# A change to a kernel

A Trainium2 kernel in raw Bass. Each change is traced through the code before it is run; then its result is given, and at the end why.

## The inputs

From the reference program:

~~~python
kernel_name = 'mk_prb_d1_jaxref_r4_8826d1'
_drawn_inputs = setup_inputs
def setup_inputs(seed: int=0):
    np.random.seed(seed)
    _w = jnp.asarray
    def _L0_attn_setup():
        import jax, jax.numpy as jnp
        import numpy as np
        DT_RANK = 64
        D_STATE = 16
        DIM_INNER = 256
        IN_FEATURES = 256
        def _combine(c1, c2):
            a1, b1 = c1
            a2, b2 = c2
            return (a1 * a2, a2 * b1 + b2)
        key = jax.random.key(seed)
        ks = jax.random.split(key, 4)
        B, L = (4, 512)
        x = jax.random.normal(ks[0], (B, L, IN_FEATURES), dtype=jnp.float32)
        W_deltaBC = jax.random.normal(ks[1], (DT_RANK + 2 * D_STATE, IN_FEATURES), dtype=jnp.float32) / np.sqrt(IN_FEATURES)
        W_dt = jax.random.normal(ks[2], (DIM_INNER, DT_RANK), dtype=jnp.float32) / np.sqrt(DT_RANK)
        b_dt = jax.random.normal(ks[3], (DIM_INNER,), dtype=jnp.float32) * 0.01
        A_log = jnp.log(jnp.tile(jnp.arange(1, D_STATE + 1, dtype=jnp.float32), (DIM_INNER, 1)))
        D_param = jnp.ones((DIM_INNER,), dtype=jnp.float32)
        return {'x': x, 'W_deltaBC': W_deltaBC, 'W_dt': W_dt, 'b_dt': b_dt, 'A_log': A_log, 'D_param': D_param}
    _L0_attn_in = _L0_attn_setup()
    def _L0_ffn_setup():
        import jax, jax.numpy as jnp
        import numpy as np
        B, S, H, E, K, F = (4, 512, 256, 8, 128, 1024)
        key = jax.random.key(seed)
        k0, k1, k2, k3 = jax.random.split(key, 4)
        sc = lambda d: 1.0 / np.sqrt(d).astype(np.float32)
        return {'x': jax.random.normal(k0, (B, S, H), jnp.float32), 'Wg': jax.random.normal(k1, (E, H), jnp.float32) * sc(H), 'W1': jax.random.normal(k2, (E, H, F), jnp.float32) * sc(H), 'b1': jnp.zeros((E, F), jnp.float32), 'W2': jax.random.normal(k3, (E, F, H), jnp.float32) * sc(F), 'b2': jnp.zeros((E, H), jnp.float32)}
    _L0_ffn_in = _L0_ffn_setup()
    _d = {'L0_attn_x': _L0_attn_in['x'], 'L0_attn_W_deltaBC': _L0_attn_in['W_deltaBC'], 'L0_attn_W_dt': _L0_attn_in['W_dt'], 'L0_attn_b_dt': _L0_attn_in['b_dt'], 'L0_attn_A_log': _L0_attn_in['A_log'], 'L0_attn_D_param': _L0_attn_in['D_param'], 'L0_ffn_Wg': _L0_ffn_in['Wg'], 'L0_ffn_W1': _L0_ffn_in['W1'], 'L0_ffn_b1': _L0_ffn_in['b1'], 'L0_ffn_W2': _L0_ffn_in['W2'], 'L0_ffn_b2': _L0_ffn_in['b2']}
    _x0 = _d['L0_attn_x']
    _d['L0_attn_x'] = jax.random.normal(jax.random.fold_in(jax.random.key(seed), 1), (32, 512, 256), dtype=_x0.dtype)
    del _x0
    return _d
def setup_inputs(seed=0):
    import zlib
    import numpy as np
    out = dict(_drawn_inputs(seed))
    spreads = {'L0_attn_D_param': (1.0, 0.2), 'L0_ffn_b1': (0.0, 0.8), 'L0_ffn_b2': (0.0, 0.764)}
    factors = {'L0_attn_b_dt': 8.0}
    for name, (base, spread) in spreads.items():
        noise = np.random.default_rng([zlib.crc32(name.encode()), seed]).standard_normal(out[name].shape)
        drawn = base * np.exp(spread * noise) if base else spread * noise
        out[name] = jnp.asarray(drawn.astype(out[name].dtype))
    for name, factor in factors.items():
        out[name] = (out[name] * factor).astype(out[name].dtype)
    return out
~~~

## The kernel

This version passes the check below. Parts that the changes do not touch are left out, as marked.

~~~python
import numpy as np
import concourse.bass as bass
from concourse import mybir
from contextlib import ExitStack
F32 = mybir.dt.float32
BF16 = mybir.dt.bfloat16
F32R = mybir.dt.float32r
U32 = mybir.dt.uint32
I32 = mybir.dt.int32
ALU = mybir.AluOpType
ACT = mybir.ActivationFunctionType
AX = mybir.AxisListType
P = 128
NB, T, D = 32, 512, 256
R, N = 64, 16
E, K, F = 8, 128, 1024
TC, HC, FC = T // P, D // P, F // P
BC = R + 2 * N
HALF = NB // 2
UB = 2
UT = UB * K
SLOTS = 4
STEPS = N // SLOTS
BODY = 4
BU = BODY * SLOTS
NJ = NB // BODY
NU = NB * SLOTS
LATE = 6
W1_PARTS = 4
EPS = 1e-5
GATE = 4
ROWS = 2 * GATE
EARLY = tuple(range(HALF + ROWS + 2, NB + 3)) + (NB + 4, NB + 6)
LEAD = len(EARLY)
def wait(eng, sem, value):
    if not (isinstance(value, int) and value <= 0):
        eng.wait_ge(sem, value)
def there(index, count):
    return not isinstance(index, int) or 0 <= index < count
def build(nc, x, wdbc, wdt, bdt, alog, dpar, wg, w1, b1, w2, b2, out):
    ctx = ExitStack()
    with ctx:
        def sb(name, shape, dt=F32):
            return ctx.enter_context(nc.sbuf_tensor(name, shape, dt))
        def bank(name):
            return ctx.enter_context(nc.psum_tensor(name, [P, 512], F32))
        def sem(name):
            return ctx.enter_context(nc.semaphore(name))
        xn_rows = nc.dram_tensor("xn_rows", [NB * T, D], F32, kind="Internal").ap()
        xn_cols = nc.dram_tensor("xn_cols", [NB, P, HC, T], F32, kind="Internal").ap()
# ... lines 51 to 76 left out
        decay = sb("decay", [P, 2, STEPS, HC, T])
        xnt = sb("xnt", [P, 2, HC, T])
        delta = sb("delta", [P, 2, HC, T])
        du = sb("du", [P, 2, HC, T])
# ... lines 81 to 95 left out
        hid = sb("hid", [P, 2, FC, UT])
        og = sb("og", [P, 2, UB, D])
# ... lines 98 to 106 left out
        at = [0]
        def small(*shape):
            n = int(np.prod(shape))
            at[0] += n
            t = hflat[:, at[0] - n:at[0]]
            return t.rearrange("p (a b) -> p a b", a=shape[0]) if len(shape) == 2 else t.rearrange(
                "p (a b c) -> p a b c", a=shape[0], b=shape[1])
# ... lines 114 to 118 left out
        wg_wide = small(HC * GATE, GATE * E)
        lgt = small(1, T)[0:GATE * E, 0]
        work = prod[:, 0, :, :]
        vals, idx_f = small(2, K), small(2, K)
        idx_u = small(2, K).bitcast(U32)
        row_i = sb("row_i", [P, 2], I32)
        row_f = sb("row_f", [P, 2])
        b2_f = prod[0:E, 1, 0, 0:D]
        b2_hi, b2_mid, b2_lo = (prod[0:E, 1, 1, i * D // 2:(i + 1) * D // 2].bitcast(BF16) for i in range(3))
        bank_b, bank_c = bank("bank_b"), bank("bank_c")
        bank_o = bank("bank_o")
        bank_t = bank("bank_t")
        bank_x = ctx.enter_context(nc.psum_tensor("bank_x", [P, HC * T], F32))
        bank_l = [bank("bank_l0"), bank("bank_l1")]
        tr_banks = bank_l + [bank_x[:, 0:T], bank_x[:, T:2 * T]]
        params_in = sem("params_in")
        b1_in = sem("b1_in")
        ident_made = sem("ident_made")
        pick_made = sem("pick_made")
# ... lines 138 to 159 left out
        lgt_done = sem("lgt_done")
# ... lines 161 to 171 left out
        picks_done = sem("picks_done")
# ... lines 173 to 191 left out
        bx_done = sem("bx_done")
        scan_done = sem("scan_done")
# ... lines 194 to 210 left out
        gelu_done = sem("gelu_done")
        down_done = sem("down_done")
        og_done = sem("og_done")
        scattered = sem("scattered")
        turn = {name: sem(f"turn_{name}") for name in ("sp", "pool", "dve", "pe")}
        def both(emit, count):
            def run(eng):
                emit(0)
                with eng.Fori(1, count - 1) as i:
                    emit(i)
                emit(count - 1)
                emit(count)
            return run
# ... lines 224 to 226 left out
            def held(sem, value):
                wait(sp, sem, value)
                if not isinstance(value, int):
                    sp.sem_inc(turn["sp"], 1)
            def load_w1(e, hc, ge):
                held(w1_lo_done, ge * W1_PARTS + hc * (W1_PARTS // 2))
                sp.dma_start(w1_raw[:], w1_tiles[e][:, hc]).then_inc(w1_in, 16)
            def load_w2(e, par, free):
                held(down_done, free)
                sp.dma_start(w2_sb[:, par], w2_tiles[e]).then_inc(w2_in[par], 16)
            def rows(q):
                for r in range(ROWS):
                    b = q * ROWS + r
                    if isinstance(q, int) and b == HALF + ROWS:
                        load_w1(0, 0, 0)
                    if there(b, NB):
                        held(xn_done, q * ROWS + r - 3)
                        sp.dma_start(xin[:, r % 4], x_tiles[b]).then_inc(x_in[r % 4], 16)
                    if there(b - 4, NB):
                        held(xnt_done, b * 2 - 6)
                        sp.dma_start(xn_cols[b - 4], xtr[:, r % 2]).then_inc(cols_out[r % 2], 16)
# ... lines 248 to 257 left out
            def residual(part):
                rows = slice(part * UB, part * UB + UB)
                sp.dma_start(out[rows], x[rows]).then_inc(resid_out[part * UB // HALF], 16)
            for part in range(4):
                residual(part)
            def move_parts(nb, par, used):
                held(hi_done, nb)
                held(c_ready, used)
                sp.dma_start(bcs[0:32, par], bc_hi[64:96, :]).then_inc(hi_moved, 16)
                held(mid_done, nb)
                sp.dma_start(bcs[32:64, par], bc_mid[64:96, :]).then_inc(mid_moved, 16)
# ... lines 269 to 271 left out
            def main(j):
                for m in range(BODY):
                    b = j * BODY + m
                    if not there(b, NB):
                        continue
                    if there(b + 2, NB):
                        held(du_done, b + 1)
                        held(skip_done, b + 1)
                        held(bc_proj, b + 1)
                        sp.dma_start(xnt[:, m % 2], xn_cols[b + 2]).then_inc(xnt_in[m % 2], 16)
                    if there(j * 2 + m // 2 + 1, NJ * 2):
                        load_w1((j * 2 + m // 2 + 1) % E, m % 2, j * 2 + m // 2 + 1)
                    if isinstance(j, int) and j == 0:
                        for part in (0, 1):
                            residual(HALF // UB + 2 * m + part)
                    if m == 0:
                        load_w2((j * 2 + 1) % E, 1, j * BU)
                    if m == 2 and there(j + 1, NJ):
                        load_w2((j * 2 + 2) % E, 0, j * BU + BU // 2)
                    if there(b + 1, NB):
                        move_parts(b + 2, (m + 1) % 2, b * N)
# ... lines 293 to 296 left out
        def _(pool):
# ... lines 298 to 309 left out
            def split_w1(ge, par, hc, piece):
                pool.wait_ge(w1_hi_done, ge * HC + hc + 1)
                w = F * HC // W1_PARTS
                cols = slice(piece * w, (piece + 1) * w)
                nc.gpsimd.tensor_tensor(w1_lo[:, par, hc, cols], w1_raw[:, cols], w1_hi[:, par, hc, cols].bitcast(F32),
                                        ALU.subtract).then_inc(w1_lo_done, 1)
# ... lines 316 to 331 left out
            def stage_idx(m, col):
                nc.gpsimd.tensor_copy(idx_st[:, m], idx_all[:, bass.ds(col, 8)]).then_inc(idx_staged, 1)
            def gather(k, sl, m, passes, ga_free):
                wait(pool, ex_tr, ga_free)
                pool.wait_ge(idx_staged, passes)
                pool.sem_inc(turn["pool"], 1)
                for i in range(UB):
                    pool.indirect_dma_start(
                        out=ex[:, k % 2, i], out_offset=None, in_=xn_rows,
                        in_offset=bass.IndirectOffsetOnAxis(ap=idx_st[:, m, 2 * sl + i:2 * sl + i + 1], axis=0),
                    ).then_inc(gathered[k % 2], 16)
            def take_delta(nb, par):
                pool.wait_ge(sp_step, nb * 2)
                nc.gpsimd.tensor_tensor(delta[:, par], delta[:, par], zabs[:], ALU.add).then_inc(delta_done, 1)
            def take_du(nb, par, loaded):
                pool.wait_ge(delta_done, nb)
                pool.wait_ge(xnt_in[par], loaded)
                nc.gpsimd.tensor_tensor(du[:, par], delta[:, par], xnt[:, par], ALU.mult).then_inc(du_done, 1)
            for piece in range(W1_PARTS // HC):
                split_w1(0, 0, 1, piece)
# ... lines 352 to 355 left out
            def main(j):
                for k in range(BU):
                    m, sl = k // SLOTS, k % SLOTS
                    u, b = j * BU + k, j * BODY + m
                    if isinstance(j, int) and j == 0 and k == 2:
                        pool.wait_ge(resid_out[0], 16 * HALF // UB)
                    if isinstance(j, int) and j == 0 and k == BU - 1:
                        pool.wait_ge(resid_out[1], 16 * HALF // UB)
                    for i in range(STEPS):
                        n = sl * STEPS + i
                        s = b * N + n
                        if there(b, NB):
                            pool.wait_ge(prod_done, s + 1)
                            if n == 0:
                                pool.wait_ge(skip_done, b + 1)
                                wait(pool, y_tr, b * 2 - 2)
                                first = skip[:]
                            else:
                                pool.wait_ge(sum_done, s)
                                first = ysum[:, m % 2]
                            nc.gpsimd.tensor_tensor(ysum[:, m % 2], first, prod[:, i], ALU.add).then_inc(sum_done, 1)
                        if sl == 3 and i == 0 and there(b, NB) and there(b + 1, NB):
                            take_delta(b + 2, (m + 1) % 2)
                            wait(pool, bx_done, b * N)
                            take_du(b + 2, (m + 1) % 2, (j * 2 + (m + 1) // 2 + 1) * 16)
                        if i % 2 == 1 and sl == 2 and there(u, NU - BU // 2):
                            split_w1(j * 2 + k // 8 + 1, (k // 8 + 1) % 2, m % 2, i // 2)
                        if i == 0:
                            if sl == 2 and there(b + 1, NB):
                                wait(pool, scattered, u * 32 - 64 * 2)
                                stage_idx((m + 1) % BODY, b * 8 + 8)
                            if there(u + 2, NU):
                                nm = ((k + 2) // SLOTS) % BODY
                                gather(k, (sl + 2) % SLOTS, nm, b + (2 if sl >= 2 else 1), u + 1)
                        if i in (1, 2) and there(u - 2, NU):
                            c = i - 1
                            sm = ((k - 2) // SLOTS) % BODY
                            pool.wait_ge(og_done, u * 2 - 2)
                            wait(pool, scattered, u * 32 - 64 + 16 * c)
                            wait(pool, y_added, b * 16 - (32 if sl == 0 else 16))
                            so = 2 * ((sl + 2) % SLOTS) + c
                            pool.sem_inc(turn["pool"], 1)
                            pool.indirect_dma_start(
                                out=out_rows,
                                out_offset=bass.IndirectOffsetOnAxis(ap=idx_st[:, sm, so:so + 1], axis=0),
                                in_=og[:, k % 2, c], in_offset=None, compute_op=ALU.add,
                            ).then_inc(scattered, 16)
                        if i == 3 and sl == 0 and there(b - 2, NB):
                            pool.wait_ge(yrow_done, b * 2 - 2)
                            if isinstance(u, int):
                                pool.wait_ge(scattered, 32 * min(u - 1, NU))
                            else:
                                pool.wait_ge(scattered, u * 32 - 32)
                            pool.dma_start(out_tiles[b - 2], yrow[:], accum_op=ALU.add).then_inc(y_added, 16)
            both(main, NJ)(pool)
        @block.scalar
        def _(act):
# ... lines 413 to 418 left out
            def round_w1(ge, par, hc, used):
                act.wait_ge(w1_in, (ge * HC + hc) * 16 + 16)
                wait(act, up_done, used)
                nc.scalar.copy(w1_hi[:, par, hc], w1_raw[:]).then_inc(w1_hi_done, 1)
            def rows(q):
                for r in range(ROWS):
# ... lines 425 to 430 left out
                    if isinstance(q, int) and b == HALF + ROWS + 1:
                        act.wait_ge(probs_tr, 1)
                        nc.scalar.copy(work[:, 0], bank_b[:]).then_inc(work_in, 1)
                    if isinstance(q, int) and b == NB:
                        round_w1(0, 0, 0, 0)
# ... lines 436 to 455 left out
            def take_bc(nb):
                act.wait_ge(bc_proj, nb)
                wait(act, hi_moved, nb * 16 - 16)
                nc.scalar.copy(bc_hi[64:96, :], bank_t[64:96, :]).then_inc(hi_done, 1)
                wait(act, z_done, nb * 2 - 2)
                nc.scalar.copy(low_hi[:], bank_t[0:R, :]).then_inc(low_hi_done, 1)
            def take_yrow(half, taken, added):
                act.wait_ge(y_tr, taken)
                wait(act, y_added, added)
                nc.scalar.copy(yrow[:, 2 * half:2 * half + 2], bank_t[:].rearrange("p (c d) -> p c d", c=2)).then_inc(yrow_done, 1)
            def take_mid(nb):
                act.wait_ge(rest_done, nb)
                wait(act, mid_moved, nb * 16 - 16)
                wait(act, lo_done, nb - 1)
                nc.scalar.copy(bc_mid[64:96, :], bc_rest[64:96, :]).then_inc(mid_done, 1)
            def take_z(nb, par, dt):
                act.wait_ge(z_done, nb * 2 - 1 + dt)
                wait(act, delta_done, nb - 1)
                wait(act, du_done, nb - 2)
                wait(act, decay_done, (nb - 2) * 2 * N)
                nc.scalar.activation(zabs[:, dt], bank_t[:], ACT.Abs, bias=bdt_sb[:, dt:dt + 1]).then_inc(z_taken, 1)
                nc.scalar.activation(delta[:, par, dt], bank_t[:], ACT.Relu, bias=bdt_sb[:, dt:dt + 1]).then_inc(z_taken, 1)
            def softplus_exp(nb):
                act.wait_ge(z_taken, nb * 4)
                nc.scalar.activation(zabs[:], zabs[:], ACT.Exp, scale=-1.0).then_inc(sp_step, 1)
            def softplus_ln(nb):
                act.wait_ge(sp_step, nb * 2 - 1)
                nc.scalar.activation(zabs[:], zabs[:], ACT.Ln, bias=1.0).then_inc(sp_step, 1)
            def skip_term(par, loaded, used):
                act.wait_ge(xnt_in[par], loaded)
                wait(act, sum_done, used)
                for dt in range(HC):
                    i = nc.scalar.activation(skip[:, dt], xnt[:, par, dt], ACT.Copy, scale=dpar_sb[:, dt:dt + 1])
                i.then_inc(skip_done, 1)
            def decays(par, dpar_, sl, free, nb):
                act.wait_ge(delta_done, nb)
                wait(act, scan_done, free)
                for i in range(STEPS):
                    n = sl * STEPS + i
                    for dt in range(HC):
                        nc.scalar.activation(decay[:, par, i, dt, 1:T], delta[:, dpar_, dt, 1:T], ACT.Exp,
                                             scale=a_sb[:, dt, n:n + 1]).then_inc(decay_done, 1)
            def gelus(u, j, k, e2, pair):
                if pair == 0:
                    act.wait_ge(staged, j * 4 + 2 * e2 + 2)
                    wait(act, down_done, u - 1)
                act.wait_ge(up_done, u * 4 + pair + 1)
                for f in (2 * pair, 2 * pair + 1):
                    nc.scalar.activation(hid[:, k % 2, f], bank_l[pair % 2][:, (f % 2) * UT:(f % 2 + 1) * UT],
                                         ACT.Gelu_apprx_tanh, bias=b1_st[:, e2, f:f + 1]).then_inc(gelu_done, 1)
            def take_ext(k, nu, used):
                act.wait_ge(ex_tr, nu)
                wait(act, up_done, used)
                nc.scalar.copy(ext_hi[:, k % 2], bank_t[:].rearrange("p (c t) -> p c t", c=HC)).then_inc(ext_hi_done, 1)
            act.wait_ge(probs_tr, 2)
            nc.scalar.copy(work[:, 1], bank_l[1][:]).then_inc(work_in, 1)
            act.wait_ge(a_made, 1)
            for par in range(2):
# ... lines 514 to 529 left out
            def main(j):
                for k in range(BU):
                    m, sl = k // SLOTS, k % SLOTS
                    u, b = j * BU + k, j * BODY + m
                    e2 = k // 8
                    if k % 8 == 0 and there(u, NU):
                        wait(act, down_done, u - 8)
                        nc.scalar.copy(b1_st[:, e2], b1_all[:, :, :].rearrange("p a f -> p (a f)")[:, bass.ds(j * 2 * FC + e2 * FC, FC)]).then_inc(staged, 1)
                        nc.scalar.copy(b2_st[:, e2], b2_all[:, bass.ds((j * 2 + e2) % E * D, D)]).then_inc(staged, 1)
                    if sl == 0 and there(b, NB):
                        nc.scalar.copy(gate_st[:, m], gate_all[:, bass.ds(b * 8, 8)]).then_inc(gates_staged, 1)
                    if there(u - 2, NU):
                        act.wait_ge(down_done, u - 1)
                        wait(act, scattered, u * 32 - 96)
                        gm = ((k - 2) // SLOTS) % BODY
                        act.wait_ge(gates_staged, b + (1 if sl >= 2 else 0))
                        for i in range(UB):
                            col = 2 * ((sl + 2) % SLOTS) + i
                            nc.scalar.activation(og[:, k % 2, i], bank_o[:, i * D:(i + 1) * D], ACT.Copy,
                                                 scale=gate_st[:, gm, col:col + 1]).then_inc(og_done, 1)
                    if there(b, NB) and there(b + 1, NB):
                        if sl == 3:
                            skip_term((m + 1) % 2, (j * 2 + (m + 1) // 2 + 1) * 16, b * N + 1)
                        if sl == 2:
                            take_z(b + 2, (m + 1) % 2, 1)
                    if sl == 3 and there(b - 1, NB):
                        take_yrow(0, b * 2 - 1, b * 16 - 16)
                    for pair in range(FC // 2):
                        if there(u, NU):
                            gelus(u, j, k, e2, pair)
                        if pair == 1 and sl == 1 and there(b, NB) and there(b + 1, NB):
                            take_mid(b + 2)
                        if pair == 1 and sl == 0 and there(u, NU - BU // 2):
                            round_w1(j * 2 + e2 + 1, (e2 + 1) % 2, m % 2, (u - k % 8) * 4)
                        if pair == 2 and there(u + 1, NU):
                            take_ext(k + 1, u + 2, u * 4)
                    if sl == 2 and there(b, NB) and there(b + 1, NB):
                        softplus_exp(b + 2)
                    if there(u + 1, NU):
                        nd = ((k + 1) // SLOTS) % 2
                        decays((k + 1) % 2, nd, (sl + 1) % SLOTS, u * 4, b + (2 if sl == 3 else 1))
                    if there(b, NB) and there(b + 1, NB):
                        if sl == 2:
                            softplus_ln(b + 2)
                        if sl == 0:
                            take_bc(b + 2)
                        if sl == 1:
                            take_z(b + 2, (m + 1) % 2, 0)
                    if sl == 3 and there(b - 1, NB):
                        take_yrow(1, b * 2, b * 16 - 16)
            both(main, NJ)(act)
        @block.vector
        def _(dve):
# ... lines 583 to 589 left out
            dve.wait_ge(row_made, 3)
            nc.vector.tensor_scalar(row_f[:, 1:2], row_f[:, 0:1], float(HALF * T), None, ALU.add).then_inc(row_made, 1)
            ops, last = 0, [0, 0]
            def top_round(half, t):
                nonlocal ops
                v8, i8, w = vals[:, half, 8 * t:8 * t + 8], idx_u[:, half, 8 * t:8 * t + 8], work[:, half]
                if t:
                    dve.wait_ge(round_op, last[half])
                nc.vector.max(v8, w).then_inc(round_op, 1)
                dve.wait_ge(round_op, ops + 1)
                nc.vector.max_index(i8, v8, w).then_inc(round_op, 1)
                nc.vector.match_replace(w, v8, w, -1.0).then_inc(round_op, 1)
                ops += 3
                last[half] = ops
# ... lines 604 to 618 left out
            def rows(q):
                for r in range(ROWS):
                    b = q * ROWS + r
                    i4 = r % 4
                    g, gp = q * 2 + r // GATE, (r // GATE + 1) % 2
                    gq = 1 - gp
                    first = r % GATE == 1 and there(g - 2, NB // GATE)
                    second = r % GATE == 3 and there(g - 2, NB // GATE)
                    lg = bank_t[:, 0:TC * GATE * E].rearrange("p (a e) -> p a e", e=E)
                    if r % GATE == 3 and there(g - 1, NB // GATE):
                        dve.wait_ge(logits_done, g * GATE)
                        wait(dve, lg_tr, g - 1)
                        nc.vector.tensor_copy(lgt, (bank_o, bank_c)[gp][0:GATE * E, :]).then_inc(lgt_done, 1)
                    if first:
                        dve.wait_ge(lg_tr, g - 1)
                        nc.vector.reduce_max(lmax[:, gq], lg, axis=AX.X).then_inc(lmax_done, 1)
                    if second:
                        dve.wait_ge(lexp_done, g - 1)
                        nc.vector.reduce_sum(lsum[:, gq], lexp[:, gq], axis=AX.X).then_inc(lnorm, 1)
# ... lines 638 to 648 left out
                    if there(b - 1, NB):
                        dve.wait_ge(rstd_done, b)
                        wait(dve, xn_done, b - 4)
                        nc.vector.scalar_tensor_tensor(out=shift[:, (r - 1) % 4], in0=mv[:, (r - 1) % 4, :, 0], scalar=-1.0,
                                                       in1=rstd[:, (r - 1) % 4], op0=ALU.mult, op1=ALU.mult).then_inc(shift_done, 1)
                    if there(b, NB):
                        dve.wait_ge(stats_done, b * TC + TC)
# ... lines 656 to 658 left out
                    if second:
                        dve.wait_ge(lnorm, g * 2 - 2)
                        nc.vector.tensor_tensor(probs[:, :, bass.ds(g * GATE - 2 * GATE, GATE), :],
                                                lexp[:, gq].rearrange("p (c b) e -> p c b e", c=TC),
                                                lrec[:, gq].rearrange("p (c b) -> p c b", c=TC).unsqueeze(3).broadcast_to([P, TC, GATE, E]),
                                                ALU.mult).then_inc(probs_done, 1)
                    if there(b, NB):
                        dve.wait_ge(mv_done, b * TC + TC)
                        nc.vector.tensor_scalar(vare[:, i4], mv[:, i4, :, 1], EPS, None, ALU.add).then_inc(vare_done, 1)
                    if isinstance(q, int) and b == 2:
                        parameters()
# ... lines 670 to 673 left out
            def take_rest(nb):
                dve.wait_ge(hi_done, nb)
                wait(dve, lo_done, nb - 1)
                nc.vector.tensor_tensor(bc_rest[64:96, :], bank_t[64:96, :], bc_hi[64:96, :],
                                        ALU.subtract).then_inc(rest_done, 1)
            def take_low(nb):
                dve.wait_ge(low_hi_done, nb)
                wait(dve, z_done, nb * 2 - 2)
                nc.vector.tensor_tensor(low_lo[:], bank_t[0:R, :], low_hi[:].bitcast(F32),
                                        ALU.subtract).then_inc(low_lo_done, 1)
            def take_lo(nb, par, used):
                dve.wait_ge(mid_done, nb)
                wait(dve, c_ready, used)
                nc.vector.tensor_tensor(bcs[64:96, par], bc_rest[64:96, :], bc_mid[64:96, :],
                                        ALU.subtract).then_inc(lo_done, 1)
            def ext_low(k, nu, used):
                dve.wait_ge(ext_hi_done, nu)
                wait(dve, up_done, used)
                nc.vector.tensor_tensor(ext_lo[:, k % 2], bank_t[:].rearrange("p (c t) -> p c t", c=HC),
                                        ext_hi[:, k % 2].bitcast(F32), ALU.subtract).then_inc(ext_lo_done, 1)
            def take_delta(nb, par):
                dve.wait_ge(sp_step, nb * 2)
                nc.vector.tensor_tensor(delta[:, par], delta[:, par], zabs[:], ALU.add).then_inc(delta_done, 1)
            def take_du(nb, par, loaded):
                dve.wait_ge(delta_done, nb)
                dve.wait_ge(xnt_in[par], loaded)
                nc.vector.tensor_tensor(du[:, par], delta[:, par], xnt[:, par], ALU.mult).then_inc(du_done, 1)
            bx = bank_x[:, :].rearrange("p (c t) -> p c t", c=HC)
            def multiply_b(s, par, b):
                dve.wait_ge(b_ready, s + 1)
                dve.wait_ge(du_done, b + 1)
                wait(dve, scan_done, s)
                nc.vector.tensor_tensor(bx, du[:, par], bank_b[:][:, None, :].broadcast_to([P, HC, T]),
                                        ALU.mult).then_inc(bx_done, 1)
            def picks_numbered(half):
                dve.wait_ge(round_op, last[half])
                nc.vector.tensor_scalar(idx_f[:, half], idx_u[:, half], row_f[:, half:half + 1], None,
                                        ALU.add).then_inc(picks, 1)
            def picks_out(half):
                dve.wait_ge(picks_tr, half + 1)
                for dst, part in ((idx_all, 0), (gate_all, 1)):
                    nc.vector.tensor_copy(dst[:, half * P:(half + 1) * P].rearrange("p (e b) -> p b e", e=E),
                                          bank_l[half][:, part * P:(part + 1) * P].rearrange("p (b e) -> p b e", e=E)
                                          ).then_inc(picks_done, 1)
            dve.wait_ge(a_exp, 1)
            nc.vector.tensor_scalar(a_sb[:], a_sb[:], -1.0, None, ALU.mult).then_inc(a_made, 1)
            dve.wait_ge(wdt_split, 1)
            nc.vector.tensor_tensor(wdt_lo[:], wdt_sb[:], wdt_hi[:].bitcast(F32), ALU.subtract).then_inc(wdt_split, 1)
# ... lines 722 to 724 left out
            dve.wait_ge(xn_tr, NB)
            nc.vector.memset(decay[:, :, :, :, 0:1], 0.0).then_inc(zero_set, 1)
            between = {1: lambda: take_rest(1), 2: lambda: take_low(1), 3: lambda: take_lo(1, 0, 0), 9: lambda: take_delta(1, 0),
                       10: lambda: take_du(1, 0, 16)}
# ... lines 729 to 735 left out
                    between[t]()
                top_round(1, t)
                if LEAD + t == K // 8:
                    picks_out(0)
            picks_numbered(1)
            dve.wait_ge(b2_moved, 16 * 3)
            multiply_b(0, 0, 0)
            ext_low(0, 1, 0)
            picks_out(1)
            def main(j):
                for k in range(BU):
                    m, sl = k // SLOTS, k % SLOTS
                    u, b = j * BU + k, j * BODY + m
                    if not there(b, NB):
                        continue
                    par = m % 2
                    for i in range(STEPS):
                        n = sl * STEPS + i
                        s = b * N + n
                        if sl == 1 and i == 0 and there(b + 1, NB):
                            take_rest(b + 2)
                        if sl == 1 and i == 1 and there(b + 1, NB):
                            take_low(b + 2)
                        dve.wait_ge(decay_done, s * 2 + 2)
                        dve.wait_ge(bx_done, s + 1)
                        wait(dve, prod_done, s - 1)
                        nc.vector.tensor_tensor_scan(state[:, i % 2].rearrange("p c t -> p (c t)"),
                                                     decay[:, k % 2, i].rearrange("p c t -> p (c t)"), bank_x[:, :], 0.0,
                                                     ALU.mult, ALU.add).then_inc(scan_done, 1)
                        if there(s + 1, NB * N):
                            multiply_b(s + 1, par if n < N - 1 else 1 - par, b if n < N - 1 else b + 1)
                        dve.wait_ge(c_ready, s + 1)
                        wait(dve, sum_done, s - 3)
                        dve.wait_ge(scan_done, s + 1)
                        nc.vector.tensor_tensor(prod[:, i], state[:, i % 2], bank_c[:][:, None, :].broadcast_to([P, HC, T]),
                                                ALU.mult).then_inc(prod_done, 1)
                        if i == 2 and there(u + 1, NU):
                            ext_low(k + 1, u + 2, u * 4)
                        if sl == 1 and i == 3 and there(b + 1, NB):
                            take_lo(b + 2, (m + 1) % 2, b * N)
            both(main, NJ)(dve)
        @block.tensor
        def _(pe):
            pe.wait_ge(ident_made, 2)
            def probs_lines(half, bank_, groups):
                pe.wait_ge(probs_done, groups)
                for c in range(TC):
                    i = nc.tensor.transpose(bank_[:, c * P:(c + 1) * P],
                                            probs[:, c, half * HALF:(half + 1) * HALF, :].rearrange("p b e -> p (b e)"), ident[:])
                i.then_inc(probs_tr, 1)
            def rows(q):
                for r in range(ROWS):
# ... lines 788 to 791 left out
                    if there(b, NB):
                        pe.wait_ge(xn_done, b + 1)
                        wait(pe, xnt_done, b * 2 - 2)
                        for hc in range(HC):
                            for c in range(TC):
                                i = nc.tensor.transpose(tr_banks[2 * par + hc][:, c * P:(c + 1) * P],
                                                        xno[:, r % 4, c, hc * P:(hc + 1) * P], ident[:])
                        i.then_inc(xn_tr, 1)
                    if there(b - 1, NB):
                        pp, place = (r - 1) % 2, (r - 1) % GATE
                        lg = (bank_o, bank_c)[(r - 1) // GATE % 2]
                        pe.wait_ge(xnt_done, b * 2)
                        if place == 0:
                            wait(pe, lgt_done, q * 2 + (r - 1) // GATE - 1)
                        if isinstance(q, int) and b == 1:
                            pe.wait_ge(wide_set, 1 + HC * GATE)
                        for hc in range(HC):
                            i = nc.tensor.matmul(lg[0:GATE * E, :], wg_wide[:, hc * GATE + place], xtr[:, pp, hc],
                                                 start=(place == 0 and hc == 0), stop=(place == GATE - 1 and hc == HC - 1))
                        i.then_inc(logits_done, 1)
                    g = q * 2 + r // GATE
                    if r % GATE == 1 and there(g - 1, NB // GATE):
                        pe.wait_ge(lgt_done, g)
                        wait(pe, lsh_done, g - 1)
                        pe.sem_inc(turn["pe"], 1)
# ... lines 817 to 821 left out
            def project(nb, par, loaded):
                pe.wait_ge(xnt_in[par], loaded)
                for hc in range(HC):
                    i = nc.tensor.matmul(bank_t[0:BC, :], wdbc_sb[:, hc], xnt[:, par, hc],
                                         start=(hc == 0), stop=(hc == HC - 1))
                i.then_inc(bc_proj, 1)
            def expand(nb, dt):
                pe.wait_ge(low_hi_done, nb)
                pe.wait_ge(low_lo_done, nb)
                cols = slice(dt * P, (dt + 1) * P)
                nc.tensor.matmul(bank_t[:], wdt_hi[:, cols], low_hi[:], start=True, stop=False)
                nc.tensor.matmul(bank_t[:], wdt_hi[:, cols], low_lo[:], start=False, stop=False)
                nc.tensor.matmul(bank_t[:], wdt_lo[:, cols], low_hi[:], start=False, stop=True).then_inc(z_done, 1)
            def chosen_columns(k, count, taken):
                pe.wait_ge(gathered[k % 2], count)
                wait(pe, ext_lo_done, taken)
                for i in range(UB):
                    for hc in range(HC):
                        o = nc.tensor.transpose(bank_t[:, hc * UT + i * K:hc * UT + (i + 1) * K],
                                                ex[:, k % 2, i, hc * P:(hc + 1) * P], ident[:])
                o.then_inc(ex_tr, 1)
            def y_rows(par, half):
                for c in (2 * half, 2 * half + 1):
                    for dt in range(HC):
                        o = nc.tensor.transpose(bank_t[:, (c % 2) * D + dt * P:(c % 2) * D + (dt + 1) * P],
                                                ysum[:, par, dt, c * P:(c + 1) * P], ident[:])
                o.then_inc(y_tr, 1)
            def spread_b(s, n, par):
                wait(pe, bx_done, s)
                nc.tensor.matmul(bank_b[:], pick[:, n:n + 1].broadcast_to([3 * 2 * N, P]), bcs[:, par],
                                 start=True, stop=True).then_inc(b_ready, 1)
            def stack_whole(b):
                pe.wait_ge(hi_moved, b * 16 + 16)
                pe.wait_ge(mid_moved, b * 16 + 16)
                pe.wait_ge(lo_done, b + 1)
            pe.wait_ge(pick_made, 4)
            pe.wait_ge(consts_set, 2)
            probs_lines(1, bank_l[1], NB // GATE)
            project(1, 0, 16)
            pe.wait_ge(hi_done, 1)
# ... lines 862 to 867 left out
            def picks_lines(half):
                pe.wait_ge(picks, half + 1)
                nc.tensor.transpose(bank_l[half][:, 0:P], idx_f[:, half], ident[:])
                nc.tensor.transpose(bank_l[half][:, P:2 * P], vals[:, half], ident[:]).then_inc(picks_tr, 1)
            picks_lines(0)
            stack_whole(0)
# ... lines 874 to 877 left out
            def main(j):
                for k in range(BU):
# ... lines 880 to 882 left out
                    for q in range(2 * STEPS):
# ... lines 884 to 910 left out
                            chosen_columns(k + 1, (j * 8 + (k + 1) // 2 + 1) * 32, u + 1)
                        if q < 4 and there(u, NU):
                            if q == 0:
                                pe.wait_ge(ext_lo_done, u + 1)
                                if k % 8 == 0:
                                    pe.wait_ge(w1_lo_done, (j * 2 + e2 + 1) * W1_PARTS)
                            wait(pe, gelu_done, u * 8 + 2 * q - 2)
                            if isinstance(u, int) and u == 0 and q == 0:
                                pe.wait_ge(picks_done, 2)
                            if isinstance(u, int) and u == 0 and q == 1:
                                pe.wait_ge(picks_done, 4)
                            for f in (2 * q, 2 * q + 1):
                                for hc in range(HC):
                                    for w, m_ in ((w1_hi, ext_hi), (w1_hi, ext_lo), (w1_lo, ext_hi)):
                                        i = nc.tensor.matmul(bank_l[q % 2][:, (f % 2) * UT:(f % 2 + 1) * UT],
                                                             w[:, e2, hc, f * P:(f + 1) * P], m_[:, k % 2, hc],
                                                             start=(hc == 0 and w is w1_hi and m_ is ext_hi),
                                                             stop=(hc == HC - 1 and w is w1_lo))
                            i.then_inc(up_done, 1)
                        if q >= 4 and there(u - 1, NU):
                            if q == 4:
                                wait(pe, og_done, u * 2 - 2)
                                pe.wait_ge(gelu_done, u * 8)
                                if k % 8 == 1:
                                    pe.wait_ge(w2_in[e2], j * 16 + 16)
                                    pe.wait_ge(staged, j * 4 + 2 * e2 + 2)
                            c = (q - 4) // 2
                            o = bank_o[:, c * D:(c + 1) * D]
                            if q % 2 == 0:
                                nc.tensor.matmul(o, ones3[:], b2_st[:, le2], start=True, stop=False)
                            for f in range(4 * (q % 2), 4 * (q % 2) + 4):
                                i = nc.tensor.matmul(o, hid[:, (k - 1) % 2, f, c * K:(c + 1) * K], w2_sb[:, le2, f],
                                                     start=False, stop=(f == FC - 1))
                            if q == 7:
                                i.then_inc(down_done, 1)
                        if q == LATE:
                            if there(u + 1, NU):
                                pe.wait_ge(ext_lo_done, u + 2)
                            if there(u, NU) and there(b + 1, NB):
# ... lines 950 to 958 left out
_NAMES = ["x", "wdbc", "wdt", "bdt", "alog", "dpar", "wg", "w1", "b1", "w2", "b2"]
def kernel(**inputs):
# ... lines 961 to 978 left out
    for name in _NAMES:
        a = np.ascontiguousarray(laid[name])
        arrays[f"in_{name}"] = a
        args.append(nc.dram_tensor(f"in_{name}", a.shape, mybir.dt.from_np(a.dtype), kind="ExternalInput").ap())
    out = nc.dram_tensor("out_0", (NB, T, D), F32, kind="ExternalOutput").ap()
# ... lines 984 to 987 left out
~~~

## The check

Each version is built for the chip and then run in the instruction-level simulator with its race detector on. The run must end, and the outputs must be finite and agree with the reference within bounds. A version can fail by a data race, a semaphore race, a deadlock, NaN or inf, wrong values, a read of memory that it has not written, or a refusal by the build. The simulator fills memory that was never written with NaN and refuses most reads of bytes that still belong to an earlier tile.

## Change 1, to the kernel above

~~~diff
--- before.py
+++ after.py
@@ -126,9 +126,8 @@
         b2_f = prod[0:E, 1, 0, 0:D]
         b2_hi, b2_mid, b2_lo = (prod[0:E, 1, 1, i * D // 2:(i + 1) * D // 2].bitcast(BF16) for i in range(3))
         bank_b, bank_c = bank("bank_b"), bank("bank_c")
-        bank_o = bank("bank_o")
         bank_t = bank("bank_t")
-        bank_x = ctx.enter_context(nc.psum_tensor("bank_x", [P, HC * T], F32))
+        bank_x = ctx.enter_context(nc.psum_tensor("bank_x", [P, 3 * T], F32))
         bank_l = [bank("bank_l0"), bank("bank_l1")]
         tr_banks = bank_l + [bank_x[:, 0:T], bank_x[:, T:2 * T]]
         params_in = sem("params_in")
@@ -376,7 +375,7 @@
                             nc.gpsimd.tensor_tensor(ysum[:, m % 2], first, prod[:, i], ALU.add).then_inc(sum_done, 1)
                         if sl == 3 and i == 0 and there(b, NB) and there(b + 1, NB):
                             take_delta(b + 2, (m + 1) % 2)
-                            wait(pool, bx_done, b * N)
+                            wait(pool, bx_done, b * N * HC)
                             take_du(b + 2, (m + 1) % 2, (j * 2 + (m + 1) // 2 + 1) * 16)
                         if i % 2 == 1 and sl == 2 and there(u, NU - BU // 2):
                             split_w1(j * 2 + k // 8 + 1, (k // 8 + 1) % 2, m % 2, i // 2)
@@ -501,7 +500,7 @@
                     wait(act, down_done, u - 1)
                 act.wait_ge(up_done, u * 4 + pair + 1)
                 for f in (2 * pair, 2 * pair + 1):
-                    nc.scalar.activation(hid[:, k % 2, f], bank_l[pair % 2][:, (f % 2) * UT:(f % 2 + 1) * UT],
+                    nc.scalar.activation(hid[:, k % 2, f], bank_l[(pair + k + 1) % 2][:, (f % 2) * UT:(f % 2 + 1) * UT],
                                          ACT.Gelu_apprx_tanh, bias=b1_st[:, e2, f:f + 1]).then_inc(gelu_done, 1)
             def take_ext(k, nu, used):
                 act.wait_ge(ex_tr, nu)
@@ -545,7 +544,7 @@
                         act.wait_ge(gates_staged, b + (1 if sl >= 2 else 0))
                         for i in range(UB):
                             col = 2 * ((sl + 2) % SLOTS) + i
-                            nc.scalar.activation(og[:, k % 2, i], bank_o[:, i * D:(i + 1) * D], ACT.Copy,
+                            nc.scalar.activation(og[:, k % 2, i], bank_l[k % 2][:, i * D:(i + 1) * D], ACT.Copy,
                                                  scale=gate_st[:, gm, col:col + 1]).then_inc(og_done, 1)
                     if there(b, NB) and there(b + 1, NB):
                         if sl == 3:
@@ -628,7 +627,7 @@
                     if r % GATE == 3 and there(g - 1, NB // GATE):
                         dve.wait_ge(logits_done, g * GATE)
                         wait(dve, lg_tr, g - 1)
-                        nc.vector.tensor_copy(lgt, (bank_o, bank_c)[gp][0:GATE * E, :]).then_inc(lgt_done, 1)
+                        nc.vector.tensor_copy(lgt, (bank_x[:, 2 * T:3 * T], bank_c)[gp][0:GATE * E, :]).then_inc(lgt_done, 1)
                     if first:
                         dve.wait_ge(lg_tr, g - 1)
                         nc.vector.reduce_max(lmax[:, gq], lg, axis=AX.X).then_inc(lmax_done, 1)
@@ -698,13 +697,17 @@
                 dve.wait_ge(delta_done, nb)
                 dve.wait_ge(xnt_in[par], loaded)
                 nc.vector.tensor_tensor(du[:, par], delta[:, par], xnt[:, par], ALU.mult).then_inc(du_done, 1)
-            bx = bank_x[:, :].rearrange("p (c t) -> p c t", c=HC)
-            def multiply_b(s, par, b):
+            def multiply_b(s, odd, par, b):
                 dve.wait_ge(b_ready, s + 1)
                 dve.wait_ge(du_done, b + 1)
-                wait(dve, scan_done, s)
-                nc.vector.tensor_tensor(bx, du[:, par], bank_b[:][:, None, :].broadcast_to([P, HC, T]),
-                                        ALU.mult).then_inc(bx_done, 1)
+                lone = odd
+                for dt in (lone, 1 - lone):
+                    at = (odd + dt) * T
+                    if dt == lone:
+                        wait(dve, scan_done, s - 1)
+                    else:
+                        wait(dve, scan_done, s)
+                    nc.vector.tensor_tensor(bank_x[:, at:at + T], du[:, par, dt], bank_b[:], ALU.mult).then_inc(bx_done, 1)
             def picks_numbered(half):
                 dve.wait_ge(round_op, last[half])
                 nc.vector.tensor_scalar(idx_f[:, half], idx_u[:, half], row_f[:, half:half + 1], None,
@@ -739,7 +742,7 @@
                     picks_out(0)
             picks_numbered(1)
             dve.wait_ge(b2_moved, 16 * 3)
-            multiply_b(0, 0, 0)
+            multiply_b(0, 0, 0, 0)
             ext_low(0, 1, 0)
             picks_out(1)
             def main(j):
@@ -757,13 +760,13 @@
                         if sl == 1 and i == 1 and there(b + 1, NB):
                             take_low(b + 2)
                         dve.wait_ge(decay_done, s * 2 + 2)
-                        dve.wait_ge(bx_done, s + 1)
+                        dve.wait_ge(bx_done, s * 2 + 2)
                         wait(dve, prod_done, s - 1)
                         nc.vector.tensor_tensor_scan(state[:, i % 2].rearrange("p c t -> p (c t)"),
-                                                     decay[:, k % 2, i].rearrange("p c t -> p (c t)"), bank_x[:, :], 0.0,
+                                                     decay[:, k % 2, i].rearrange("p c t -> p (c t)"), bank_x[:, i % 2 * T:(i % 2 + HC) * T], 0.0,
                                                      ALU.mult, ALU.add).then_inc(scan_done, 1)
                         if there(s + 1, NB * N):
-                            multiply_b(s + 1, par if n < N - 1 else 1 - par, b if n < N - 1 else b + 1)
+                            multiply_b(s + 1, (i + 1) % 2, par if n < N - 1 else 1 - par, b if n < N - 1 else b + 1)
                         dve.wait_ge(c_ready, s + 1)
                         wait(dve, sum_done, s - 3)
                         dve.wait_ge(scan_done, s + 1)
@@ -799,7 +802,7 @@
                         i.then_inc(xn_tr, 1)
                     if there(b - 1, NB):
                         pp, place = (r - 1) % 2, (r - 1) % GATE
-                        lg = (bank_o, bank_c)[(r - 1) // GATE % 2]
+                        lg = (bank_x[:, 2 * T:3 * T], bank_c)[(r - 1) // GATE % 2]
                         pe.wait_ge(xnt_done, b * 2)
                         if place == 0:
                             wait(pe, lgt_done, q * 2 + (r - 1) // GATE - 1)
@@ -847,7 +850,7 @@
                                                 ysum[:, par, dt, c * P:(c + 1) * P], ident[:])
                 o.then_inc(y_tr, 1)
             def spread_b(s, n, par):
-                wait(pe, bx_done, s)
+                wait(pe, bx_done, s * 2)
                 nc.tensor.matmul(bank_b[:], pick[:, n:n + 1].broadcast_to([3 * 2 * N, P]), bcs[:, par],
                                  start=True, stop=True).then_inc(b_ready, 1)
             def stack_whole(b):
@@ -914,7 +917,12 @@
                                 pe.wait_ge(ext_lo_done, u + 1)
                                 if k % 8 == 0:
                                     pe.wait_ge(w1_lo_done, (j * 2 + e2 + 1) * W1_PARTS)
-                            wait(pe, gelu_done, u * 8 + 2 * q - 2)
+                            if q == 0:
+                                wait(pe, gelu_done, u * 8)
+                            if q == 1:
+                                wait(pe, og_done, u * 2 - 2)
+                            if q >= 2:
+                                pe.wait_ge(gelu_done, u * 8 + 2 * q - 2)
                             if isinstance(u, int) and u == 0 and q == 0:
                                 pe.wait_ge(picks_done, 2)
                             if isinstance(u, int) and u == 0 and q == 1:
@@ -922,20 +930,20 @@
                             for f in (2 * q, 2 * q + 1):
                                 for hc in range(HC):
                                     for w, m_ in ((w1_hi, ext_hi), (w1_hi, ext_lo), (w1_lo, ext_hi)):
-                                        i = nc.tensor.matmul(bank_l[q % 2][:, (f % 2) * UT:(f % 2 + 1) * UT],
+                                        i = nc.tensor.matmul(bank_l[(q + k + 1) % 2][:, (f % 2) * UT:(f % 2 + 1) * UT],
                                                              w[:, e2, hc, f * P:(f + 1) * P], m_[:, k % 2, hc],
                                                              start=(hc == 0 and w is w1_hi and m_ is ext_hi),
                                                              stop=(hc == HC - 1 and w is w1_lo))
                             i.then_inc(up_done, 1)
                         if q >= 4 and there(u - 1, NU):
                             if q == 4:
+                                pe.wait_ge(gelu_done, u * 8 + (6 if there(u, NU) else 0))
                                 wait(pe, og_done, u * 2 - 2)
-                                pe.wait_ge(gelu_done, u * 8)
                                 if k % 8 == 1:
                                     pe.wait_ge(w2_in[e2], j * 16 + 16)
                                     pe.wait_ge(staged, j * 4 + 2 * e2 + 2)
                             c = (q - 4) // 2
-                            o = bank_o[:, c * D:(c + 1) * D]
+                            o = bank_l[(k + 1) % 2][:, c * D:(c + 1) * D]
                             if q % 2 == 0:
                                 nc.tensor.matmul(o, ones3[:], b2_st[:, le2], start=True, stop=False)
                             for f in range(4 * (q % 2), 4 * (q % 2) + 4):
~~~

### Trace

1. Diff by hunk.
- Allocation: `bank_o` goes; `bank_x` grows from `HC * T` to `3 * T` fp32 (call its banks x0, x1, x2).
- Pool: the wait before `take_du` becomes `bx_done, b * N * HC`.
- ACT `gelus`: reads `bank_l[(pair + k + 1) % 2]`.
- ACT og copy: reads `bank_l[k % 2]`.
- DVE rows and PE rows: gate logits move from `bank_o` to x2.
- `multiply_b`: two multiplies, two `bx_done` increments, per-bank `scan_done` waits; callers pass a parity.
- Scan: reads `bank_x[:, i % 2 * T:(i % 2 + HC) * T]`, waits `bx_done, s * 2 + 2`.
- `spread_b`: waits `bx_done, s * 2`.
- PE up-projection: writes `bank_l[(q + k + 1) % 2]`, new waits for q = 0, 1; the `picks_done` waits are unchanged.
- PE down-projection: writes `bank_l[(k + 1) % 2]`, with a gelu wait of `u * 8 + 6`.

2. PSUM space. Before: b, c, o, t, two for x, two for l, which is 8 banks. After: b, c, t, three for x, two for l, again 8. T = 512 fp32 is 2 KiB, so each slice is one bank. `bank_x[:, 2 * T:3 * T][0:GATE * E, :]` slices an AP again, as the `tr_banks` entries do. It fits.

3. Does `multiply_b` put values where the scan looks? Even s: dt 0 goes to x0, dt 1 to x1; the scan with i even reads x0 and x1. Odd s: `lone` = 1, dt 1 at (1+1)T = x2, then dt 0 at x1; the scan reads x1, x2 as dt 0, dt 1. Since s = 16b + 4·sl + i, the parity of s + 1 is `(i + 1) % 2`. Layout agrees. Each multiply has one PSUM input (`bank_b`) and one SBUF input (`du`), within the one-PSUM-input limit the Trainium skill's PSUM page gives for VectorE.

4. Are those overwrites guarded? At s = 2 the lone bank x0 was last read by scan 0, and the wait is `scan_done` 1; x1 was read by scan 1, and the wait is 2. At s = 511 the lone bank x2 was read by scan 509, and the wait is 510. Both match. `bx_done` reaches 2s + 2 after step s: the scan waits 2s + 2, `spread_b(s)` waits 2s so both reads of `bank_b` for s - 1 are over, and Pool's `b * 32` covers image b - 1. Only DVE increments it, in order. Printed users are all rescaled.

5. Is x2 free at its first multiply? Gate groups 0, 2, 4, 6 use it; DVE itself copies it out under `logits_done`, and `lgt_done` to PE to `lg_tr` returns to DVE. The transposes in x0 and x1 use other banks. Closed.

6. Bank rotation in steady state, u = 5, k = 5. Up q = 0, 1, 2, 3 write banks 0, 1, 0, 1; gelu pairs read (pair + 6) % 2 = 0, 1, 0, 1. Down for unit 4 writes bank 0. At trip 6 og reads `bank_l[0]`. Readers and writers agree.

7. Guards at u = 5. q = 0 writes bank 0; trip 4 left its q = 3 result there ((3+4+1) % 2 = 0), and `gelu_done` 40 covers units 0 to 4. q = 1 writes bank 1, which held unit 3's down result; `og_done` 8 covers units 0 to 3. q = 2 waits 42, meaning pair 0 is read; q = 3 waits 44. Down at q = 4 overwrites pair 2's bank and waits 46. At the tail u = 128 there is no up-projection, so the wait is 1024 = 128·8. All close.

8. Could the 8u + 6 wait deadlock? ACT issues the pair-2 gelus before `take_ext` in that pair, and they need `up_done` 4u + 3, already issued by PE at q = 2. og at trip u needs `down_done` u - 1 from trip u - 1. `take_mid` in pair 1 waits on DVE's `take_rest`, issued ahead of that trip's first scan. No printed cycle.

9. First trip, u = 0, k = 0. Before: q = 0 wrote `bank_l[0]` and q = 1 wrote `bank_l[1]`. Now q = 0 writes `bank_l[(0 + 0 + 1) % 2]`, which is `bank_l[1]`, and q = 1 writes `bank_l[0]`. The waits stay: q = 0 has `picks_done` 2, q = 1 has 4. `picks_out(half)` copies twice from `bank_l[half]`, one increment each: 2 means bank 0 has been read, 4 means bank 1 has. So q = 0 writes bank 1 while only bank 0's read is awaited. `gelu_done` with value 0 is skipped.

10. Does another wait order it? `ext_lo_done` 1 comes from `ext_low(0, 1, 0)`, which DVE issues before `picks_out(1)`. Whatever `ext_low(0)` depends on cannot depend on `picks_out(1)` without a deadlock, so the first gather and `take_ext` do not supply the order. `multiply_b(0, 0, 0, 0)` is also before it, so `bx_done` 2 does not help. `w1_lo_done` 4 counts Pool's weight splits, whose printed waits reach only `w1_hi_done`. Parts of PE `main` (884 to 910) and its prelude are left out; the printed lines supply no other wait on `picks_done` 4 before q = 0.

11. Consequence. Right after `ext_low(0)` PE may start its matmuls into bank 1 while DVE's two copies of idx and gate picks still read it. The PSUM page says engines must be kept apart by semaphore per bank and quadrant, and names TensorE write against VectorE read a collision. Both cover 128 partitions; the first f pair fills columns 0 to 511 and the copies read 0 to 255. They share bytes as well as bank.

12. Weighing. The scan banking, the counts and the steady rotation hold. The one fault is the start-up guard whose two values were not swapped with the banks. It is an unordered write and read on the first unit; corrupted picks could follow, but the unordered access itself is met first. Forecast: a data race on `bank_l[1]` between PE's first up-projection and `picks_out(1)`.

Verdict before the run: it fails with a data race (chance of passing: 5 in 100).

### Result

The version failed with a data race.

~~~text
PsumBankConflict: PSUM bank conflict (core 0): PE WRITE(bank_l1) and the earlier DVE READ(bank_l1) both use PSUM bank 7, partitions 0-31, and nothing orders them: the earlier instruction is DVE instruction #499 and engine PE is only synchronized with DVE instructions through #497.
Prior Instruction I-6705 : DVE TensorCopy out=[dt.float32@gate_all_set+128:[[256, 128], [1, 16], [16, 8]]] in=[dt.float32@bank_l1_set+128:[[512, 128], [1, 128]]]  update:S[picks_done]++1
Current Instruction I-10619 :  PE Matmult wait:S[picks_done]>=2 out=[dt.float32@bank_l1_set:[[512, 128], [1, 256]]] in=[dt.float32r@ext_hi_set:[[1024, 128], [1, 256]], dt.float32r@w1_hi_set:[[4096, 128], [1, 128]]] start_tensor_calc=True stop_tensor_calc=False tile_size=(128, 128) tile_position=(0, 0) 
~~~

## Trying a fix

Steps 9 to 11 found this fault: PE I-10619 writes `bank_l1` on `picks_done` >= 2 while DVE I-6705 (#499), the second `picks_out(1)` copy, is unordered beyond #497. The q = 0 guard must ask for 4, since q = 0 now takes bank 1.

~~~diff
--- before.py
+++ after.py
@@ -925,5 +925,5 @@
                                 pe.wait_ge(gelu_done, u * 8 + 2 * q - 2)
                             if isinstance(u, int) and u == 0 and q == 0:
-                                pe.wait_ge(picks_done, 2)
+                                pe.wait_ge(picks_done, 4)
                             if isinstance(u, int) and u == 0 and q == 1:
                                 pe.wait_ge(picks_done, 4)
~~~

Four `picks_done` increments cover all copies of `picks_out`, so both banks are read before the first up-projection. The q = 1 wait becomes redundant. The risk is a deadlock: `picks_out(1)` needs `picks_tr` 2, whose PE transposes likely stand in the left-out prelude, and DVE reaches it before its first scan. The rotation and scan counts close on recount; a fault in left-out lines remains possible but less likely. Chance of passing: 90 in 100.

The patched version passed the check.

The run confirms that `picks_done` 4 at q = 0 ends the race without a deadlock; the patched version was not run on a chip. The patch cures the fault: 4 is the lowest count that covers bank 1's reads. It gives up the overlap of the first up-projection with `picks_out(1)` and leaves the q = 1 wait redundant. Flipping the rotation's parity at its four uses would be another place to mend.

## Why change 1 failed

A start-up guard must cover the last read of the bank that its first write takes. The order of the `picks_out` copies in the code gives the counts; the PSUM page of the Trainium skill asks for a semaphore between a TensorE write and a VectorE read of one bank and quadrant. Before the change, `bank_l[q % 2]` matched the guards.

On a chip. That page measures the overlap on trn2 as `PSUM_COLLISION` with wrong reads, so a chip would be harmed whenever the two overlap; not run here.

The trace in hindsight. Step 9 decided it: it evaluated the rotated index at k = 0 and matched it against the counts 2 and 4. Step 11 holds too: it named the engines and the bank. Step 10 leaned on left-out lines of PE `main` and the prelude; the message settles that no other order reaches PE. The patched version bears out steps 2 to 8 as far as the simulator goes: it keeps the three-bank `bank_x`, the doubled `bx_done` counts, the whole rotation and the 8u + 6 wait.

To carry over. When a change rotates which PSUM bank an iteration uses, evaluate the new index at the first trip and check that the one-time start-up wait, or another order that reaches the writer, still covers the earlier readers of that bank.
